# A change to a kernel

A Trainium2 kernel in Tile for eight cores. Each change is traced through the code before it is run; then its result is given, and at the end why.

## The inputs

From the reference program:

~~~python
kernel_name = 'mk_seq_preln_d1_jaxref_r8_56d71a'
_drawn_inputs = setup_float32
def setup_float32(seed: int=0):
    np.random.seed(seed)
    _w = jnp.asarray
    def _L0_attn_setup():
        import math
        import jax, jax.numpy as jnp
        import numpy as np
        B, T, H = (2, 256, 128)
        NH, WINDOW = (16, 32)
        HD = H // NH
        key = jax.random.key(0)
        ks = jax.random.split(key, 4)
        x = jax.random.normal(ks[0], (B, T, H), dtype=jnp.float32)
        W_qkv = jax.random.normal(ks[1], (H, 3 * H), dtype=jnp.float32) * (1.0 / math.sqrt(H))
        b_qkv = jnp.zeros((3 * H,), dtype=jnp.float32)
        W_out = jax.random.normal(ks[2], (H, H), dtype=jnp.float32) * (1.0 / math.sqrt(H))
        b_out = jnp.zeros((H,), dtype=jnp.float32)
        return {'x': x, 'W_qkv': W_qkv, 'b_qkv': b_qkv, 'W_out': W_out, 'b_out': b_out}
    _L0_attn_in = _L0_attn_setup()
    def _L0_ffn_setup():
        import jax, jax.numpy as jnp
        import numpy as np
        DIM = 128
        HID = 512
        E = 8
        TOPK = 2
        ALPHA = 2.0
        B, T = (1, 256)
        DOWN_SCALE = 0.01
        key = jax.random.key(0)
        ks = jax.random.split(key, 8)
        s = 1.0 / np.sqrt(DIM)
        sh = 1.0 / np.sqrt(HID)
        return {'x': jax.random.normal(ks[0], (B, T, DIM), jnp.float32), 'w_router': jax.random.uniform(ks[1], (DIM, E), jnp.float32, -s, s), 'w_up': jax.random.uniform(ks[2], (E - 1, DIM, HID), jnp.float32, -s, s), 'w_gate': jax.random.uniform(ks[3], (E - 1, DIM, HID), jnp.float32, -s, s), 'w_down': jax.random.normal(ks[4], (E - 1, HID, DIM), jnp.float32) * DOWN_SCALE, 'ws_up': jax.random.uniform(ks[5], (DIM, HID), jnp.float32, -s, s), 'ws_gate': jax.random.uniform(ks[6], (DIM, HID), jnp.float32, -s, s), 'ws_down': jax.random.normal(ks[7], (HID, DIM), jnp.float32) * DOWN_SCALE}
    _L0_ffn_in = _L0_ffn_setup()
    _d = {'L0_attn_x': _L0_attn_in['x'], 'L0_attn_W_qkv': _L0_attn_in['W_qkv'], 'L0_attn_b_qkv': _L0_attn_in['b_qkv'], 'L0_attn_W_out': _L0_attn_in['W_out'], 'L0_attn_b_out': _L0_attn_in['b_out'], 'L0_ffn_w_router': _L0_ffn_in['w_router'], 'L0_ffn_w_up': _L0_ffn_in['w_up'], 'L0_ffn_w_gate': _L0_ffn_in['w_gate'], 'L0_ffn_w_down': _L0_ffn_in['w_down'], 'L0_ffn_ws_up': _L0_ffn_in['ws_up'], 'L0_ffn_ws_gate': _L0_ffn_in['ws_gate'], 'L0_ffn_ws_down': _L0_ffn_in['ws_down']}
    _x0 = _d['L0_attn_x']
    _d['L0_attn_x'] = jax.random.normal(jax.random.fold_in(jax.random.key(0), 1), (8, 512, 128), dtype=_x0.dtype)
    del _x0
    return _d
def setup_float32(seed=0):
    import zlib
    import numpy as np
    out = dict(_drawn_inputs(seed))
    spreads = {'L0_attn_b_qkv': (0.0, 0.1), 'L0_attn_b_out': (0.0, 0.1)}
    factors = {'L0_ffn_w_router': 3.015,
     'L0_ffn_w_up': 2.869,
     'L0_ffn_w_gate': 2.977,
     'L0_ffn_w_down': 2.875}
    for name, (base, spread) in spreads.items():
        noise = np.random.default_rng([zlib.crc32(name.encode()), seed]).standard_normal(out[name].shape)
        drawn = base * np.exp(spread * noise) if base else spread * noise
        out[name] = jnp.asarray(drawn.astype(out[name].dtype))
    for name, factor in factors.items():
        out[name] = (out[name] * factor).astype(out[name].dtype)
    return out
def setup_inputs():
    return {k: jnp.asarray(v).astype(jnp.bfloat16) for k, v in setup_float32(0).items()}
~~~

## The kernel

This version passes the check below.

~~~python
import numpy as np
import ml_dtypes
import concourse.bass as bass
import concourse.tile as tile
from concourse import mybir
F32 = mybir.dt.float32
F16 = mybir.dt.float16
BF16 = mybir.dt.bfloat16
I32 = mybir.dt.int32
ACT = mybir.ActivationFunctionType
OP = mybir.AluOpType
AX = mybir.AxisListType
NEG = -1e30
def input_shard_spec():
    return {"L0_attn_x": (("core_a", "core_b", "hbm"), None, None)}
def _consts():
    p = np.arange(128)
    c = p // 32
    qq = p % 32
    k = np.arange(64)
    ident = np.eye(128)
    mask = np.where((k[None] >= qq[:, None] + 1) & (k[None] <= qq[:, None] + 32), 0.0, NEG)
    mask0 = np.where((k[None] >= 32) & (mask == 0.0), 0.0, NEG)
    irep = (qq[:, None] == np.arange(32)[None]).astype(np.float64)
    hm = ((qq[:, None] // 8) == np.arange(4)[None]).astype(np.float64)
    aneg = np.where((p % 8 == 0)[:, None], -1.0, 0.0) * np.ones((1, 64))
    tri = (p[:, None] >= p[None, :]).astype(np.float64)
    ones = np.ones((128, 128))
    iota = np.ones((128, 1)) * np.arange(256)[None]
    c16a = np.concatenate([ident, hm, aneg], axis=1).astype(np.float16)
    c16 = np.concatenate([tri, ones, iota], axis=1).astype(np.float16)
    cbf = np.concatenate([ident, mask, mask0, irep], axis=1).astype(ml_dtypes.bfloat16)
    return c16a, c16, cbf
def kernel(tc: tile.TileContext, ins: dict, outs: list) -> None:
    nc = tc.nc
    x = ins["L0_attn_x"]
    out = outs[0]
    c16a_np, c16_np, cbf_np = _consts()
    c16a_d = nc.inline_tensor(c16a_np, name="c16a")
    c16_d = nc.inline_tensor(c16_np, name="c16")
    cbf_d = nc.inline_tensor(cbf_np, name="cbf")
    from contextlib import ExitStack
    with ExitStack() as es:
        sb = es.enter_context(tc.tile_pool(name="sb", bufs=1))
        wk = es.enter_context(tc.tile_pool(name="wk", bufs=2))
        ps = es.enter_context(tc.tile_pool(name="ps", bufs=1, space=bass.MemoryType.PSUM))
        es_pro = ExitStack()
        ps_pro = es_pro.enter_context(tc.tile_pool(name="ps_pro", bufs=1, space=bass.MemoryType.PSUM))
        es_ms = ExitStack()
        es_ms.enter_context(tc.manual_schedule())
        ones32 = sb.tile([128, 16], F32, name="ones32")
        nc.vector.memset(ones32[:], 1.0)
        dummy = sb.tile([1, 2], F32, name="dummy")
        nc.scalar.activation(out=dummy[:, 0:1], in_=ones32[0:1, 0:1], func=ACT.Exp)
        xn_t = sb.tile([128, 2, 2, 128], BF16, name="x_nat")
        xr = x[0, :, :].rearrange("(h p j) d -> p h j d", h=2, p=128)
        nc.sync.dma_start(out=xn_t[:, 0, :, :], in_=xr[:, 0, :, :])
        c16a = sb.tile([128, c16a_np.shape[1]], F16, name="c16as")
        nc.scalar.dma_start(out=c16a[:], in_=c16a_d[:, :])
        nc.sync.dma_start(out=xn_t[:, 1, :, :], in_=xr[:, 1, :, :])
        wqkv = sb.tile([128, 384], BF16, name="wqkv")
        nc.sync.dma_start(out=wqkv[:], in_=ins["L0_attn_W_qkv"][:, :])
        cbf = sb.tile([128, cbf_np.shape[1]], BF16, name="cbfs")
        nc.scalar.dma_start(out=cbf[:], in_=cbf_d[:, :])
        bq3 = sb.tile([3, 128], BF16, name="bq3")
        nc.scalar.dma_start(out=bq3[:], in_=ins["L0_attn_b_qkv"][:].rearrange("(c p) -> c p", p=128))
        wout = sb.tile([128, 128], BF16, name="wout")
        nc.sync.dma_start(out=wout[:], in_=ins["L0_attn_W_out"][:, :])
        bo = sb.tile([128, 128], BF16, name="bo")
        nc.sync.dma_start(out=bo[:], in_=ins["L0_attn_b_out"][:].unsqueeze(0).to_broadcast([128, 128]))
        wr = sb.tile([128, 8], BF16, name="wr")
        nc.sync.dma_start(out=wr[:], in_=ins["L0_ffn_w_router"][:, :])
        c16 = sb.tile([128, c16_np.shape[1]], F16, name="c16s")
        nc.sync.dma_start(out=c16[:], in_=c16_d[:, :])
        wu = sb.tile([128, 8, 512], BF16, name="wu")
        wg = sb.tile([128, 8, 512], BF16, name="wg")
        wd = sb.tile([128, 8, 4, 128], BF16, name="wd")
        nc.sync.dma_start(out=wu[:, 7, :], in_=ins["L0_ffn_ws_up"][:, :])
        nc.sync.dma_start(out=wg[:, 7, :], in_=ins["L0_ffn_ws_gate"][:, :])
        for e in range(7):
            nc.sync.dma_start(out=wu[:, e, :], in_=ins["L0_ffn_w_up"][e, :, :])
            nc.sync.dma_start(out=wg[:, e, :], in_=ins["L0_ffn_w_gate"][e, :, :])
        nc.sync.dma_start(out=wd[:, 7, :, :], in_=ins["L0_ffn_ws_down"][:, :].rearrange("(j p) d -> p j d", p=128))
        for e in range(7):
            nc.sync.dma_start(out=wd[:, e, :, :], in_=ins["L0_ffn_w_down"][e, :, :].rearrange("(j p) d -> p j d", p=128))
        id16 = c16a[:, 0:128]
        hm = c16a[:, 128:132]
        aneg = c16a[:, 132:196]
        idbf = cbf[:, 0:128]
        mask = cbf[:, 128:192]
        mask0 = cbf[:, 192:256]
        irep = cbf[:, 256:288]
        tri16 = c16[:, 0:128]
        ones16 = c16[:, 128:256]
        iota16 = c16[:, 256:512]
        SC = 1.0 / np.sqrt(8.0)
        PE = nc.tensor
        mhalf = sb.tile([128, 2], F32, name="mhalf")
        nc.gpsimd.memset(mhalf[:], -0.5)
        zero = sb.tile([128, 256], BF16, name="zero")
        nc.vector.memset(zero[:], 0.0)
        xnT = sb.tile([128, 544], F16, name="xnT")
        nc.vector.memset(xnT[:, 0:32], 0.0)
        qT = sb.tile([128, 512], F16, name="qT")
        kT = sb.tile([128, 544], F16, name="kT")
        nc.vector.memset(kT[:, 0:32], 0.0)
        Qz = sb.tile([128, 4, 512], F16, name="Qz")
        Kz = sb.tile([128, 4, 544], F16, name="Kz")
        nc.vector.memset(Kz[:, :, 0:32], 0.0)
        VW = sb.tile([128, 8, 2, 16, 9], F16, name="VW")
        nc.gpsimd.memset(VW[:], 0.0)
        m16s = []
        for n in range(4):
            mt_ = sb.tile([128, 288], F16, name=f"m16_{n}")
            nc.vector.memset(mt_[:], 0.0)
            m16s.append(mt_)
        x1 = sb.tile([128, 4, 128], F32, name="x1")
        rgs, xn2s, xn2Ts, xss = [], [], [], []
        for hf in range(2):
            xn2s.append(sb.tile([128, 2, 128], F16, name=f"xn2_{hf}"))
            xn2Ts.append(sb.tile([128, 256], F16, name=f"xn2T_{hf}"))
            xss.append(sb.tile([128, 512], BF16, name=f"xs_{hf}"))
            rg = sb.tile([1, 18], I32, name=f"rg_{hf}")
            nc.vector.memset(rg[:, 15:16], -1)
            nc.vector.memset(rg[:, 16:17], 1)
            nc.vector.memset(rg[:, 17:18], 2)
            rgs.append(rg)
        mines = [sb.tile([128, 2, 128], BF16, name=f"mine{k}") for k in range(2)]
        everys = [sb.tile([128, 8, 256], BF16, name=f"every{k}") for k in range(2)]
        hmx = sb.tile([128, 4, 256], F16, name="hmx")
        bcol = sb.tile([128, 3], F32, name="bcol")
        bqs = sb.tile([128, 1], F32, name="bqs")
        xb = sb.tile([128, 4, 128], F32, name="xb")
        iota8 = sb.tile([128, 8], F32, name="iota8")
        T = {}
        def ln_stats(src, hf, nm):
            st = wk.tile([128, 2, 6], F32, name="st" + nm, tag="st" + nm)
            mv = T["mv" + nm, hf] = wk.tile([128, 2, 2], F32, name="mv" + nm, tag="mv" + nm)
            for k in range(2):
                nc.vector.bn_stats(out=st[:, k, :], in_=src[:, k, :])
            for k in range(2):
                nc.vector.bn_aggr(out=mv[:, k, :], in_=st[:, k, :])
            ve = wk.tile([128, 2], F32, name="ve" + nm, tag="ve" + nm)
            nc.vector.tensor_scalar(out=ve[:], in0=mv[:, :, 1], scalar1=1e-5, scalar2=None, op0=OP.add)
            rs = T["rs" + nm, hf] = wk.tile([128, 2], F32, name="rs" + nm, tag="rs" + nm)
            nc.gpsimd.tensor_tensor(out=rs[:], in0=ve[:], in1=mhalf[:], op=OP.pow)
        def ln_norm(src, dst, hf, nm):
            mv, rs = T["mv" + nm, hf], T["rs" + nm, hf]
            for k in range(2):
                nc.vector.tensor_scalar(out=dst[:, k, :], in0=src[:, k, :], scalar1=mv[:, k, 0:1],
                                        scalar2=rs[:, k:k + 1], op0=OP.subtract, op1=OP.mult)
        def warm(ap, n):
            for _ in range(n):
                nc.tensor.matmul(ap, lhsT=zero[:, 0:128], rhs=zero[:], start=True, stop=True)
        def p_bias():
            bps = ps.tile([128, 4], BF16, name="bps", tag="psA")
            nc.tensor.transpose(out=bps[:, 0:3], in_=bq3[:], identity=idbf[0:3, 0:3])
            nc.vector.tensor_copy(out=bcol[:], in_=bps[:, 0:3])
            nc.vector.tensor_scalar(out=bqs[:], in0=bcol[:, 0:1], scalar1=SC, scalar2=None, op0=OP.mult)
        def p_hmx():
            for g in range(4):
                nc.scalar.activation(out=hmx[:, g, :], in_=zero[:], func=ACT.Identity, bias=hm[:, g:g + 1])
        def p_norm(hf):
            xn = T["xn", hf] = wk.tile([128, 2, 128], F16, name="xn", tag="xn")
            ln_norm(xn_t[:, hf, :, :], xn, hf, "a")
        def p_T(hf):
            tp = ps.tile([128, 2, 128], F16, name="tp", tag="psA")
            for j in range(2):
                nc.tensor.transpose(out=tp[:, j, :], in_=T["xn", hf][:, j, :], identity=id16)
            nc.scalar.activation(out=xnT[:, 32 + 256 * hf:288 + 256 * hf].rearrange("d (p j) -> d j p", j=2), in_=tp[:],
                                 func=ACT.Copy)
        def p_qk(hf):
            ks = slice(32 + 256 * hf, 288 + 256 * hf)
            pk = T["pk", hf] = ps_pro.tile([128, 256], F32, name="pk", tag=f"pk{hf}")
            pq = T["pq", hf] = ps_pro.tile([128, 256], F32, name="pq", tag=f"pq{hf}")
            nc.tensor.matmul(pk[:], lhsT=wqkv[:, 128:256], rhs=xnT[:, ks], start=True, stop=True)
            nc.tensor.matmul(pq[:], lhsT=wqkv[:, 0:128], rhs=xnT[:, ks], start=True, stop=True)
        def p_q(hf):
            nc.scalar.activation(out=qT[:, 256 * hf:256 * hf + 256], in_=T["pq", hf][:], func=ACT.Identity,
                                 bias=bqs[:], scale=SC)
        def p_k(hf):
            ks = slice(32 + 256 * hf, 288 + 256 * hf)
            nc.vector.tensor_scalar(out=kT[:, ks], in0=T["pk", hf][:], scalar1=bcol[:, 1:2], scalar2=None, op0=OP.add)
        def p_kz(hf, part=None):
            lo, n = (0, 256) if part is None else (128 * part, 128)
            ks = slice(32 + 256 * hf + lo, 32 + 256 * hf + lo + n)
            nc.vector.tensor_tensor(out=Kz[:, :, ks], in0=kT[:, ks].unsqueeze(1).to_broadcast([128, 4, n]),
                                    in1=hmx[:, :, 0:n], op=OP.mult)
        def p_qz(hf):
            cs = slice(256 * hf, 256 * hf + 256)
            nc.gpsimd.tensor_tensor(out=Qz[:, :, cs], in0=qT[:, cs].unsqueeze(1).to_broadcast([128, 4, 256]), in1=hmx[:],
                                    op=OP.mult)
        def p_v(hf):
            pv = ps.tile([128, 4, 16, 8], F32, name="pv", tag="psA")
            for p4 in range(4):
                base = xnT[:, 64 * (4 * hf + p4):64 * (4 * hf + p4) + 96]
                for par in range(2):
                    nc.tensor.matmul(pv[64 * par:64 * par + 64, p4, :, :].rearrange("p a b -> p (a b)"),
                                     lhsT=base[:, 32 * par:32 * par + 64], rhs=wqkv[:, 256:384], start=True, stop=True)
            T["pv", hf] = pv
        def p_vwd(hf):
            pv = T["pv", hf]
            nc.vector.tensor_copy(out=VW[0:64, 4 * hf:4 * hf + 4, 0, :, 0:8], in_=pv[0:64])
        def p_vwa(hf):
            pv = T["pv", hf]
            nc.scalar.activation(out=VW[64:128, 4 * hf:4 * hf + 4, 1, :, 0:8], in_=pv[64:128], func=ACT.Copy)
        Ss, Ts, Mzs, PTs, Os = {}, {}, {}, {}, {}
        def scores(i, rp):
            u = Ss[i, rp] = ps_att.tile([128, 2, 512], F32, name="U", tag="U")
            for c in range(4):
                b = 4 * i + c
                mk = mask0 if b == 0 else mask
                for rl in range(2):
                    rr = slice(64 * rp + 32 * rl, 64 * rp + 32 * rl + 32)
                    o = u[32 * c:32 * c + 32, rl, 0:256].rearrange("p (g k) -> p g k", g=4)
                    nc.tensor.matmul(o, lhsT=qT[rr, 32 * b:32 * b + 32], rhs=Kz[rr, :, 32 * b:32 * b + 64],
                                     start=True, stop=False, tile_position=(rr.start, 32 * c))
                    nc.tensor.matmul(o, lhsT=irep[rr, :], rhs=mk[rr, :].unsqueeze(1).to_broadcast([32, 4, 64]),
                                     start=False, stop=True, tile_position=(rr.start, 32 * c))
        def rowmax(i, rp):
            m = m16s[2 * (i % 2) + rp]
            nc.vector.tensor_reduce(out=m[:, 0:288].rearrange("p (g x) -> p g x", x=72)[:, :, 0:64].rearrange(
                "p g (r y) -> p r g y", y=32)[:, :, :, 0], in_=Ss[i, rp][:, :, 0:256].rearrange("p r (g k) -> p r g k", g=4),
                axis=AX.X, op=OP.max)
        def maxT(i, rp):
            u = Ss[i, rp]
            hp = slice(64 * rp, 64 * rp + 64)
            for g in range(4):
                nc.tensor.matmul(u[hp, g // 2, 128 * (g % 2):128 * (g % 2) + 128],
                                 lhsT=m16s[2 * (i % 2) + rp][:, 64 * g:64 * g + 64], rhs=id16, start=True, stop=True,
                                 tile_position=(0, 64 * rp))
            mz = Mzs[i, rp] = wk.tile([128, 4, 128], F16, name="Mz", tag=f"Mz{rp}")
            nc.scalar.activation(out=mz[hp, :, :].rearrange("p (b g) q -> p b (g q)", b=2), in_=u[hp, :, 0:256], func=ACT.Copy)
        def scoresT(i, rp):
            u = Ss[i, rp]
            if (i // 2) not in PTs:
                PTs[i // 2] = wk.tile([128, 2, 4, 2, 4, 32], F16, name="PT", tag="PT")
            for prl in range(2):
                for par in range(2):
                    c = 2 * prl + par
                    b = 4 * i + c
                    mk = mask0 if b == 0 else mask
                    for rl in range(2):
                        rr = slice(64 * rp + 32 * rl, 64 * rp + 32 * rl + 32)
                        o = u[64 * par:64 * par + 64, rl, 256 + 128 * prl:384 + 128 * prl].rearrange("p (g q) -> p g q", g=4)
                        tp_ = (rr.start, 64 * par)
                        nc.tensor.matmul(o, lhsT=kT[rr, 32 * b:32 * b + 64], rhs=Qz[rr, :, 32 * b:32 * b + 32],
                                         start=True, stop=False, tile_position=tp_)
                        nc.tensor.matmul(o, lhsT=mk[rr, :], rhs=irep[rr, :].unsqueeze(1).to_broadcast([32, 4, 32]),
                                         start=False, stop=False, tile_position=tp_)
                        nc.tensor.matmul(o, lhsT=aneg[rr, :], rhs=Mzs[i, rp][rr, :, 32 * c:32 * c + 32],
                                         start=False, stop=True, tile_position=tp_)
            nc.scalar.activation(out=PTs[i // 2][:, i % 2, 2 * rp:2 * rp + 2, :, :, :].rearrange("p r a g q -> p r (a g q)"),
                                 in_=u[:, :, 256:512], func=ACT.Exp)
        def pv_(i):
            hf, il = i // 2, i % 2
            if il == 0:
                Os[hf] = ps.tile([128, 2, 16, 9], F32, name="O", tag="psB")
            for a in range(2):
                p4 = 2 * il + a
                for h in range(16):
                    nc.tensor.matmul(Os[hf][32 * p4:32 * p4 + 32, :, h, :],
                                     lhsT=PTs[hf][:, il, h // 4, a, h % 4, :],
                                     rhs=VW[:, 4 * hf + p4, :, h, :], start=True, stop=True, tile_position=(0, 32 * p4))
        def t_norm(hf):
            O = Os[hf]
            rec = wk.tile([128, 2, 16], F32, name="rec", tag="rec")
            nc.vector.reciprocal(out=rec[:], in_=O[:, :, :, 8])
            On = T["On", hf] = wk.tile([128, 2, 16, 8], F16, name="On", tag="On")
            nc.vector.tensor_tensor(out=On[:].rearrange("p a h d -> p (a h) d"),
                                    in0=O[:, :, :, 0:8].rearrange("p a h d -> p (a h) d"),
                                    in1=rec[:].rearrange("p a h -> p (a h)").unsqueeze(2).to_broadcast([128, 32, 8]),
                                    op=OP.mult)
        def t_T(hf):
            ot = ps.tile([128, 2, 128], F16, name="ot", tag="ps" + "AB"[hf])
            for par in range(2):
                nc.tensor.transpose(out=ot[:, par, :], in_=T["On", hf][:, par, :, :].rearrange("p h d -> p (h d)"), identity=id16)
            OT = T["OT", hf] = wk.tile([128, 256], F16, name="OT", tag="OT")
            nc.scalar.activation(out=OT[:].rearrange("f (a b q) -> f b a q", a=4, b=2),
                                 in_=ot[:].rearrange("f b (a q) -> f b a q", a=4), func=ACT.Identity, bias=bcol[:, 2:3])
        def t_out(hf):
            op_ = ps.tile([128, 2, 128], F32, name="op", tag="ps" + "AB"[hf])
            for j in range(2):
                nc.tensor.matmul(op_[:, j, :], lhsT=T["OT", hf][:].rearrange("f (p j) -> f j p", j=2)[:, j, :], rhs=wout[:],
                                 start=True, stop=True)
            T["op", hf] = op_
        def t_x1(hf):
            op_ = T["op", hf]
            nc.vector.tensor_tensor(out=x1[:, 2 * hf:2 * hf + 2, :], in0=op_[:], in1=xb[:, 2 * hf:2 * hf + 2, :], op=OP.add)
            ln_stats(x1[:, 2 * hf:2 * hf + 2, :], hf, "b")
        def t_xn2(hf):
            ln_norm(x1[:, 2 * hf:2 * hf + 2, :], xn2s[hf], hf, "b")
        def t_tp2(hf):
            tp2 = ps.tile([128, 2, 128], F16, name="tp2", tag="ps" + "AB"[hf])
            for j in range(2):
                nc.tensor.transpose(out=tp2[:, j, :], in_=xn2s[hf][:, j, :], identity=id16)
            nc.scalar.activation(out=xn2Ts[hf][:], in_=tp2[:].rearrange("d j p -> d (j p)"), func=ACT.Copy)
            nc.scalar.activation(out=xss[hf][:, 0:256], in_=tp2[:].rearrange("d j p -> d (j p)"), func=ACT.Copy)
        def r_top(hf):
            lg = ps.tile([128, 2, 8], F32, name="lg", tag="ps" + "AB"[hf])
            for j in range(2):
                nc.tensor.matmul(lg[:, j, :], lhsT=xn2Ts[hf][:, 128 * j:128 * j + 128], rhs=wr[:], start=True, stop=True)
            mx = wk.tile([128, 2, 8], F32, name="mx", tag="mx")
            ix = wk.tile([128, 2, 8], mybir.dt.uint32, name="ix", tag="ix")
            for j in range(2):
                nc.vector.max(out=mx[:, j, :], in_=lg[:, j, :])
            for j in range(2):
                nc.vector.max_index(out=ix[:, j, :], in_max=mx[:, j, :], in_values=lg[:, j, :])
            oh = T["oh", hf] = wk.tile([128, 8, 2], F16, name="oh", tag="oh")
            nc.vector.tensor_tensor(out=oh[:].rearrange("p e j -> p j e"), in0=iota8[:].unsqueeze(1).to_broadcast([128, 2, 8]),
                                    in1=ix[:, :, 0:1].to_broadcast([128, 2, 8]), op=OP.is_equal)
            ls = T["ls", hf] = wk.tile([128, 2, 8], F32, name="ls", tag="ls")
            nc.vector.tensor_tensor(out=ls[:], in0=lg[:], in1=mx[:, :, 0:1].to_broadcast([128, 2, 8]), op=OP.subtract)
        def r_slots(hf):
            oh = T["oh", hf]
            TR = ps.tile([128, 2, 16], F32, name="TR", tag="ps" + "AB"[hf])
            ohf = oh[:].rearrange("p e j -> p (e j)")
            nc.tensor.matmul(TR[:, 0, :], lhsT=ones16, rhs=ohf, start=True, stop=True)
            nc.tensor.matmul(TR[:, 1, :], lhsT=tri16, rhs=ohf, start=True, stop=True)
            incl = wk.tile([128, 8, 2], F32, name="incl", tag="incl")
            nc.vector.tensor_tensor_scan(out=incl[:].rearrange("p e j -> p (e j)"), data0=ones32[:], data1=TR[:, 0, :],
                                         initial=0.0, op0=OP.mult, op1=OP.add)
            rg = rgs[hf]
            cnt = wk.tile([1, 8], F32, name="cnt", tag="cnt")
            st = wk.tile([1, 8], F32, name="st_", tag="st_")
            g1 = wk.tile([1, 8], F32, name="g1", tag="g1")
            st2 = wk.tile([1, 8], F32, name="st2", tag="st2")
            posr = wk.tile([128, 8, 2], F32, name="posr", tag="posr")
            posm = wk.tile([128, 8, 2], F32, name="posm", tag="posm")
            pos = T["pos", hf] = wk.tile([128, 2], F32, name="pos", tag="pos")
            perm = wk.tile([128, 2, 256], F16, name="perm", tag="perm")
            nc.vector.tensor_reduce(out=cnt[:], in_=TR[0:1, 0, :].rearrange("p (e j) -> p e j", j=2), axis=AX.X, op=OP.add)
            nc.vector.tensor_tensor(out=posr[:].rearrange("p e j -> p (e j)"), in0=incl[:].rearrange("p e j -> p (e j)"),
                                    in1=TR[:, 1, :], op=OP.subtract)
            nc.vector.tensor_tensor(out=st[:], in0=incl[0:1, :, 1], in1=cnt[:], op=OP.subtract)
            nc.vector.tensor_tensor(out=posm[:], in0=posr[:], in1=oh[:], op=OP.mult)
            nc.vector.tensor_scalar(out=g1[:], in0=cnt[:], scalar1=1.0, scalar2=None, op0=OP.min)
            nc.vector.tensor_scalar(out=rg[:, 0:8], in0=cnt[:], scalar1=1.0, scalar2=None, op0=OP.max)
            nc.vector.tensor_reduce(out=pos[:], in_=posm[:].rearrange("p e j -> p j e"), axis=AX.X, op=OP.add)
            nc.vector.scalar_tensor_tensor(out=st2[:], in0=st[:], scalar=255.0, in1=g1[:], op0=OP.add, op1=OP.mult)
            nc.vector.tensor_scalar(out=perm[:, 0, :], in0=iota16, scalar1=pos[:, 0:1], scalar2=None, op0=OP.is_equal)
            nc.vector.tensor_scalar(out=rg[:, 8:15], in0=st2[:, 0:7], scalar1=1.0, scalar2=None, op0=OP.add)
            nc.vector.tensor_scalar(out=perm[:, 1, :], in0=iota16, scalar1=pos[:, 1:2], scalar2=None, op0=OP.is_equal)
            T["perm", hf] = perm
        def r_xp(hf):
            perm = T["perm", hf]
            xp = ps.tile([128, 256], F32, name="xp", tag="ps" + "AB"[hf])
            for j in range(2):
                nc.tensor.matmul(xp[:], lhsT=xn2s[hf][:, j, :], rhs=perm[:, j, :], start=(j == 0), stop=(j == 1))
            nc.scalar.activation(out=xss[hf][:, 256:512], in_=xp[:], func=ACT.Copy)
        def r_regs(hf):
            rg = rgs[hf]
            _, vals = nc.values_load_multi_w_load_instructions(
                rg[:], engines=[mybir.EngineType.PE], min_val=-1, max_val=512,
                skip_runtime_bounds_check_because="counts and starts of 256 slots, at most 511 by construction")
            vm1, v1, v2 = vals[15], vals[16], vals[17]
            sr = [PE.shape_register(8 * hf + i) for i in range(8)]
            shp = [[(v1, vals[e]), (vals[8 + e], v2), (v1, v1), (v1, v1)] for e in range(7)]
            shp.append([(vm1, vals[7]), (v1, v1), (v1, v1), (v1, v1)])
            PE.move_shape(sr[4:8], shp[4:8])
            PE.move_shape(sr[0:4], shp[0:4])
            T["sr", hf] = sr
        def r_soft(hf):
            th = wk.tile([128, 16], F32, name="th", tag="th")
            nc.scalar.activation(out=th[:], in_=T["ls", hf][:].rearrange("p j e -> p (j e)"), func=ACT.Tanh, scale=0.5)
            den = wk.tile([128, 16], F32, name="den", tag="den")
            nc.scalar.activation(out=den[:], in_=th[:], func=ACT.Copy, scale=-1.0, bias=1.0)
            T["den", hf] = den
        def r_soft2(hf):
            rden = wk.tile([128, 16], F32, name="rden", tag="rden")
            nc.vector.reciprocal(out=rden[:], in_=T["den", hf][:])
            esum = wk.tile([128, 2], F32, name="esum", tag="esum")
            nc.vector.tensor_reduce(out=esum[:], in_=rden[:].rearrange("p (j e) -> p j e", j=2), axis=AX.X, op=OP.add)
            es4 = wk.tile([128, 2], F32, name="es4", tag="es4")
            nc.vector.tensor_scalar(out=es4[:], in0=esum[:], scalar1=-4.0, scalar2=None, op0=OP.add)
            p2 = T["p2", hf] = wk.tile([128, 2], F32, name="p2", tag="p2")
            nc.vector.reciprocal(out=p2[:], in_=es4[:])
        def r_soft3(hf):
            p2 = T["p2", hf]
            permp = wk.tile([128, 2, 256], BF16, name="permp", tag="permp")
            for j in range(2):
                nc.vector.tensor_scalar(out=permp[:, j, :], in0=iota16, scalar1=T["pos", hf][:, j:j + 1], scalar2=p2[:, j:j + 1],
                                        op0=OP.is_equal, op1=OP.mult)
            T["permp", hf] = permp
        def r_soft4(hf):
            permp = T["permp", hf]
            ptp = ps.tile([128, 2, 256], BF16, name="ptp", tag="ps" + "AB"[hf])
            for j in range(2):
                for sblk in range(2):
                    nc.tensor.transpose(out=ptp[:, sblk, 128 * j:128 * j + 128],
                                        in_=permp[:, j, 128 * sblk:128 * sblk + 128], identity=idbf)
            permT = T["permT", hf] = wk.tile([128, 2, 256], BF16, name="permT", tag="permT")
            nc.scalar.activation(out=permT[:], in_=ptp[:], func=ACT.Copy)
        def rev(ap):
            return ap[:, ::-1]
        def f_chunk(hf, c):
            sr, xs = T["sr", hf], xss[hf]
            if c == 0:
                T["h", hf] = wk.tile([128, 4, 512], BF16, name="h", tag="h")
            h = T["h", hf]
            G = ps_f.tile([128, 512], F32, name="G", tag="G")
            U = ps_f.tile([128, 512], F32, name="Up", tag="Up")
            for m in range(2):
                W = wg if m == 0 else wu
                bank = (G, U)[m][:]
                nc.tensor.matmul(rev(bank[:, 256:512]).shape_from_register(sr[7]), lhsT=W[:, 7, 128 * c:128 * c + 128],
                                 rhs=rev(zero[:]).shape_from_register(sr[7]), start=True, stop=True)
                for e in range(7):
                    nc.tensor.matmul(bank.shape_from_register(sr[e]), lhsT=W[:, e, 128 * c:128 * c + 128],
                                     rhs=xs[:].shape_from_register(sr[e]), start=True, stop=True)
                nc.tensor.matmul(bank[:, 0:256], lhsT=W[:, 7, 128 * c:128 * c + 128], rhs=xs[:, 0:256], start=True, stop=True)
            sg = wk.tile([128, 512], BF16, name="sg", tag="sg")
            nc.scalar.activation(out=sg[:], in_=G[:], func=ACT.Silu)
            T["gu", hf, c] = (sg, U)
        def f_h(hf, c):
            h = T["h", hf]
            sg, U = T["gu", hf, c]
            nc.vector.tensor_tensor(out=h[:, c, :], in0=sg[:], in1=U[:], op=OP.mult)
        def f_down(hf, c):
            sr, h = T["sr", hf], T["h", hf]
            if c == 0:
                yT = T["yT", hf] = ps_f.tile([128, 512], F32, name="yT", tag="yT", bufs=1)
                T["po", hf] = ps_f.tile([128, 2, 128], F32, name="po", tag="po", bufs=1)
                nc.tensor.matmul(rev(yT[:, 256:512]).shape_from_register(sr[7]), lhsT=wd[:, 7, 0, :],
                                 rhs=rev(zero[:]).shape_from_register(sr[7]), start=True, stop=False, skip_group_check=True)
            yT, po = T["yT", hf], T["po", hf]
            for e in range(7):
                nc.tensor.matmul(yT[:].shape_from_register(sr[e]), lhsT=wd[:, e, c, :],
                                 rhs=h[:, c, :].shape_from_register(sr[e]), start=False, stop=(c == 3), skip_group_check=True)
            for j in range(2):
                nc.tensor.matmul(po[:, j, :], lhsT=h[:, c, 128 * j:128 * j + 128], rhs=wd[:, 7, c, :],
                                 start=(c == 0 and j == 0), stop=False, skip_group_check=True)
        def f_out(hf):
            yT, po = T["yT", hf], T["po", hf]
            ysT = wk.tile([128, 256], BF16, name="ysT", tag="ysT")
            nc.scalar.activation(out=ysT[:], in_=yT[:, 256:512], func=ACT.Copy)
            yp = ps.tile([128, 2, 128], BF16, name="yp", tag="ps" + "AB"[hf])
            for sblk in range(2):
                nc.tensor.transpose(out=yp[:, sblk, :], in_=ysT[:, 128 * sblk:128 * sblk + 128], identity=idbf)
            ys = wk.tile([128, 2, 128], BF16, name="ys", tag="ys")
            nc.vector.tensor_copy(out=ys[:], in_=yp[:])
            for j in range(2):
                for sblk in range(2):
                    nc.tensor.matmul(po[:, j, :], lhsT=T["permT", hf][:, sblk, 128 * j:128 * j + 128], rhs=ys[:, sblk, :],
                                     start=False, stop=(sblk == 1), skip_group_check=True)
            nc.vector.tensor_tensor(out=mines[hf][:], in0=po[:], in1=x1[:, 2 * hf:2 * hf + 2, :], op=OP.add)
        wrm = ps.tile([128, 512], F32, name="wrm", tag="psB")
        def w_(k):
            warm(wrm[:, 0:256], k)
        def send(hf):
            ev, mn = everys[hf], mines[hf]
            with tc.collective(replica_groups=[list(range(8))], shared_outs=[ev[:]], sems=1) as cc:
                (recv,) = cc.sems
                cc.remote_dma_broadcast_einops(ev[:], mn[:].rearrange("p k d -> p (k d)"), remote_sem=recv, repeat="R p f -> S p R f")
                cc.wait_inc(recv, 16, acquire=[ev[:]])
        def store(hf):
            for k in range(2):
                eng = (nc.sync, nc.scalar)[k]
                eng.dma_start(out=out[4 * k:4 * k + 4, 256 * hf:256 * hf + 256, :].rearrange("r (p j) d -> p r (j d)", p=128),
                              in_=everys[hf][:, 4 * k:4 * k + 4, :])
        w_(18)
        p_hmx()
        ln_stats(xn_t[:, 0, :, :], 0, "a")
        ln_stats(xn_t[:, 1, :, :], 1, "a")
        nc.gpsimd.memset(VW[0:64, :, 0, :, 8:9], 1.0)
        nc.gpsimd.memset(VW[64:128, :, 1, :, 8:9], 1.0)
        p_norm(0); p_T(0)
        p_bias(); p_norm(1)
        w_(3)
        p_qk(0); p_q(0); p_k(0); p_T(1); p_kz(0, 0); p_qz(0)
        p_v(0)
        p_qk(1); p_q(1)
        w_(4)
        es_pro.close()
        es_att = ExitStack()
        ps_att = es_att.enter_context(tc.tile_pool(name="ps_att", bufs=3, space=bass.MemoryType.PSUM))
        U = [(i, rp) for i in range(4) for rp in range(2)]
        def unit_top(n):
            scores(*U[n]); rowmax(*U[n])
        scores(*U[0]); p_k(1); rowmax(*U[0])
        scores(*U[1]); p_kz(0, 1); rowmax(*U[1])
        p_qz(1)
        w_(6)
        maxT(*U[0])
        maxT(*U[1]); w_(2); unit_top(2); w_(2); scoresT(*U[0])
        p_kz(1); p_vwa(0)
        nc.gpsimd.tensor_tensor(out=xb[:], in0=xn_t[:].rearrange("p h j d -> p (h j) d"),
                                in1=bo[:].unsqueeze(1).to_broadcast([128, 4, 128]), op=OP.add)
        w_(2); maxT(*U[2]); w_(2); unit_top(3); w_(2); scoresT(*U[1])
        p_vwd(0)
        w_(2); maxT(*U[3]); unit_top(4); scoresT(*U[2]); pv_(0); p_v(1)
        nc.vector.tensor_copy(out=iota8[:], in_=iota16[:, 0:8])
        p_vwd(1)
        maxT(*U[4]); p_vwa(1); unit_top(5); scoresT(*U[3])
        maxT(*U[5]); unit_top(6); scoresT(*U[4]); pv_(1)
        t_norm(0)
        maxT(*U[6]); unit_top(7); scoresT(*U[5]); t_T(0)
        maxT(*U[7]); scoresT(*U[6]); t_out(0); t_x1(0); pv_(2)
        scoresT(*U[7])
        nc.scalar.activation(out=dummy[:, 1:2], in_=ones32[0:1, 0:1], func=ACT.Silu)
        t_xn2(0); t_tp2(0)
        pv_(3); t_norm(1); t_T(1); r_top(0); t_out(1); r_slots(0); t_x1(1); r_xp(0); r_regs(0)
        r_soft(0)
        es_att.close()
        ps_f = es.enter_context(tc.tile_pool(name="ps_f", bufs=2, space=bass.MemoryType.PSUM))
        t_xn2(1)
        f_chunk(0, 0); t_tp2(1); f_h(0, 0); f_chunk(0, 1)
        r_top(1); f_h(0, 1); f_down(0, 0); r_slots(1); f_chunk(0, 2); r_xp(1)
        r_regs(1)
        f_h(0, 2); r_soft2(0); r_soft3(0); f_down(0, 1); f_chunk(0, 3); f_h(0, 3); r_soft4(0); f_down(0, 2)
        f_chunk(1, 0); r_soft(1); f_h(1, 0); f_down(0, 3); f_out(0); send(0); f_chunk(1, 1); f_h(1, 1); f_down(1, 0); r_soft2(1); r_soft3(1)
        f_chunk(1, 2); f_h(1, 2); f_down(1, 1); r_soft4(1); f_chunk(1, 3); f_h(1, 3); f_down(1, 2); f_down(1, 3)
        f_out(1)
        send(1)
        store(0)
        store(1)
        es_ms.close()
~~~

## The check

Each version is built for the chip and then run in the instruction-level simulator with its race detector on. The run must end, and the outputs must be finite and agree with the reference within bounds. A version can fail by a data race, a semaphore race, a deadlock, NaN or inf, wrong values, a read of memory that it has not written, or a refusal by the build. The simulator fills memory that was never written with NaN and refuses most reads of bytes that still belong to an earlier tile. Tile gives a tile its slot at its first write; tiles of one tag take their slots in the order in which the code first writes them, while other ready work may be reordered; a deadlock over slots is found when the kernel is built. The race detector takes semaphore waits and drains, with what follows from them, as order. Queue order serves between TensorE's matmuls and transposes, except in the row-tile case below; on another engine it does not order a compute instruction's write after an earlier compute instruction's read, whatever the distance. It also counts as data races, when nothing orders them, two engines on one PSUM bank and 32-partition quadrant, reads included; two matmuls from different row tiles of one tiling mode into one bank and quadrant; and two Pool instructions in which different Q7 cores both read or both write the same 16 partitions, the cores being counted from each operand's start partition. A wait on an engine's compute instruction covers its earlier compute instructions. Most reads of SBUF or PSUM bytes last written under another tensor's name are refused, padding included.

## Change 1, to the kernel above

~~~diff
--- before.py
+++ after.py
@@ -44,6 +44,8 @@
         sb = es.enter_context(tc.tile_pool(name="sb", bufs=1))
         wk = es.enter_context(tc.tile_pool(name="wk", bufs=2))
         ps = es.enter_context(tc.tile_pool(name="ps", bufs=1, space=bass.MemoryType.PSUM))
+        es_s0 = ExitStack()
+        ps_s0 = es_s0.enter_context(tc.tile_pool(name="ps_s0", bufs=1, space=bass.MemoryType.PSUM))
         es_pro = ExitStack()
         ps_pro = es_pro.enter_context(tc.tile_pool(name="ps_pro", bufs=1, space=bass.MemoryType.PSUM))
         es_ms = ExitStack()
@@ -110,8 +112,8 @@
         VW = sb.tile([128, 8, 2, 16, 9], F16, name="VW")
         nc.gpsimd.memset(VW[:], 0.0)
         m16s = []
-        for n in range(4):
-            mt_ = sb.tile([128, 288], F16, name=f"m16_{n}")
+        for n in range(2):
+            mt_ = sb.tile([128, 544], F16, name=f"m16_{n}")
             nc.vector.memset(mt_[:], 0.0)
             m16s.append(mt_)
         x1 = sb.tile([128, 4, 128], F32, name="x1")
@@ -204,54 +206,59 @@
         def p_vwa(hf):
             pv = T["pv", hf]
             nc.scalar.activation(out=VW[64:128, 4 * hf:4 * hf + 4, 1, :, 0:8], in_=pv[64:128], func=ACT.Copy)
-        Ss, Ts, Mzs, PTs, Os = {}, {}, {}, {}, {}
-        def scores(i, rp):
-            u = Ss[i, rp] = ps_att.tile([128, 2, 512], F32, name="U", tag="U")
-            for c in range(4):
-                b = 4 * i + c
-                mk = mask0 if b == 0 else mask
-                for rl in range(2):
-                    rr = slice(64 * rp + 32 * rl, 64 * rp + 32 * rl + 32)
-                    o = u[32 * c:32 * c + 32, rl, 0:256].rearrange("p (g k) -> p g k", g=4)
-                    nc.tensor.matmul(o, lhsT=qT[rr, 32 * b:32 * b + 32], rhs=Kz[rr, :, 32 * b:32 * b + 64],
-                                     start=True, stop=False, tile_position=(rr.start, 32 * c))
-                    nc.tensor.matmul(o, lhsT=irep[rr, :], rhs=mk[rr, :].unsqueeze(1).to_broadcast([32, 4, 64]),
-                                     start=False, stop=True, tile_position=(rr.start, 32 * c))
-        def rowmax(i, rp):
-            m = m16s[2 * (i % 2) + rp]
-            nc.vector.tensor_reduce(out=m[:, 0:288].rearrange("p (g x) -> p g x", x=72)[:, :, 0:64].rearrange(
-                "p g (r y) -> p r g y", y=32)[:, :, :, 0], in_=Ss[i, rp][:, :, 0:256].rearrange("p r (g k) -> p r g k", g=4),
-                axis=AX.X, op=OP.max)
-        def maxT(i, rp):
-            u = Ss[i, rp]
-            hp = slice(64 * rp, 64 * rp + 64)
-            for g in range(4):
-                nc.tensor.matmul(u[hp, g // 2, 128 * (g % 2):128 * (g % 2) + 128],
-                                 lhsT=m16s[2 * (i % 2) + rp][:, 64 * g:64 * g + 64], rhs=id16, start=True, stop=True,
-                                 tile_position=(0, 64 * rp))
-            mz = Mzs[i, rp] = wk.tile([128, 4, 128], F16, name="Mz", tag=f"Mz{rp}")
-            nc.scalar.activation(out=mz[hp, :, :].rearrange("p (b g) q -> p b (g q)", b=2), in_=u[hp, :, 0:256], func=ACT.Copy)
-        def scoresT(i, rp):
-            u = Ss[i, rp]
-            if (i // 2) not in PTs:
-                PTs[i // 2] = wk.tile([128, 2, 4, 2, 4, 32], F16, name="PT", tag="PT")
-            for prl in range(2):
-                for par in range(2):
-                    c = 2 * prl + par
+        Ss, Mzs, PTs, Os = {}, {}, {}, {}
+        def scores(i):
+            u = Ss[i] = (ps_s0 if i % 2 == 0 else ps_att).tile([128, 2, 512], F32, name="S", tag="S")
+            for rp in range(2):
+                if rp == 1:
+                    nc.tensor.drain()
+                for c in range(4):
                     b = 4 * i + c
                     mk = mask0 if b == 0 else mask
                     for rl in range(2):
                         rr = slice(64 * rp + 32 * rl, 64 * rp + 32 * rl + 32)
-                        o = u[64 * par:64 * par + 64, rl, 256 + 128 * prl:384 + 128 * prl].rearrange("p (g q) -> p g q", g=4)
-                        tp_ = (rr.start, 64 * par)
-                        nc.tensor.matmul(o, lhsT=kT[rr, 32 * b:32 * b + 64], rhs=Qz[rr, :, 32 * b:32 * b + 32],
-                                         start=True, stop=False, tile_position=tp_)
-                        nc.tensor.matmul(o, lhsT=mk[rr, :], rhs=irep[rr, :].unsqueeze(1).to_broadcast([32, 4, 32]),
-                                         start=False, stop=False, tile_position=tp_)
-                        nc.tensor.matmul(o, lhsT=aneg[rr, :], rhs=Mzs[i, rp][rr, :, 32 * c:32 * c + 32],
-                                         start=False, stop=True, tile_position=tp_)
-            nc.scalar.activation(out=PTs[i // 2][:, i % 2, 2 * rp:2 * rp + 2, :, :, :].rearrange("p r a g q -> p r (a g q)"),
-                                 in_=u[:, :, 256:512], func=ACT.Exp)
+                        o = u[32 * c:32 * c + 32, rl, 256 * rp:256 * rp + 256].rearrange("p (g k) -> p g k", g=4)
+                        nc.tensor.matmul(o, lhsT=qT[rr, 32 * b:32 * b + 32], rhs=Kz[rr, :, 32 * b:32 * b + 64],
+                                         start=True, stop=False, tile_position=(rr.start, 32 * c))
+                        nc.tensor.matmul(o, lhsT=irep[rr, :], rhs=mk[rr, :].unsqueeze(1).to_broadcast([32, 4, 64]),
+                                         start=False, stop=True, tile_position=(rr.start, 32 * c))
+        def rowmax(i):
+            m = m16s[i % 2]
+            o = m[:].rearrange("p (g x) -> p g x", x=136)[:, :, 0:128].rearrange("p g (s r y) -> p r s g y", s=2, r=2)[:, :, :, :, 0]
+            nc.vector.tensor_reduce(out=o, in_=Ss[i][:].rearrange("p r (s g k) -> p r s g k", s=2, g=4), axis=AX.X, op=OP.max)
+        def maxT(i):
+            u = Ss[i]
+            for g in range(4):
+                nc.tensor.matmul(u[:, 0, 128 * g:128 * g + 128], lhsT=m16s[i % 2][:, 128 * g:128 * g + 128], rhs=id16,
+                                 start=True, stop=True)
+            mz = Mzs[i] = wk.tile([128, 4, 128], F16, name="Mz", tag="Mz")
+            nc.scalar.activation(out=mz[:].rearrange("p g q -> p (g q)"), in_=u[:, 0, :], func=ACT.Copy)
+        def scoresT(i):
+            u = ps_att.tile([128, 2, 512], F32, name="T", tag="T")
+            if (i // 2) not in PTs:
+                PTs[i // 2] = wk.tile([128, 2, 4, 2, 4, 32], F16, name="PT", tag="PT")
+            for rp in range(2):
+                if rp == 1:
+                    nc.tensor.drain()
+                for prl in range(2):
+                    for par in range(2):
+                        c = 2 * prl + par
+                        b = 4 * i + c
+                        mk = mask0 if b == 0 else mask
+                        for rl in range(2):
+                            rr = slice(64 * rp + 32 * rl, 64 * rp + 32 * rl + 32)
+                            cc = 256 * rp + 128 * prl
+                            o = u[64 * par:64 * par + 64, rl, cc:cc + 128].rearrange("p (g q) -> p g q", g=4)
+                            tp_ = (rr.start, 64 * par)
+                            nc.tensor.matmul(o, lhsT=kT[rr, 32 * b:32 * b + 64], rhs=Qz[rr, :, 32 * b:32 * b + 32],
+                                             start=True, stop=False, tile_position=tp_)
+                            nc.tensor.matmul(o, lhsT=mk[rr, :], rhs=irep[rr, :].unsqueeze(1).to_broadcast([32, 4, 32]),
+                                             start=False, stop=False, tile_position=tp_)
+                            nc.tensor.matmul(o, lhsT=aneg[rr, :], rhs=Mzs[i][rr, :, 32 * c:32 * c + 32],
+                                             start=False, stop=True, tile_position=tp_)
+            nc.scalar.activation(
+                out=PTs[i // 2][:, i % 2, :, :, :, :].rearrange("p (s r) a g q -> p r s (a g q)", s=2),
+                in_=u[:].rearrange("p r (s x) -> p r s x", s=2), func=ACT.Exp)
         def pv_(i):
             hf, il = i // 2, i % 2
             if il == 0:
@@ -464,44 +471,39 @@
         ln_stats(xn_t[:, 1, :, :], 1, "a")
         nc.gpsimd.memset(VW[0:64, :, 0, :, 8:9], 1.0)
         nc.gpsimd.memset(VW[64:128, :, 1, :, 8:9], 1.0)
-        p_norm(0); p_T(0)
-        p_bias(); p_norm(1)
+        p_norm(0); p_T(0); p_norm(1)
         w_(3)
-        p_qk(0); p_q(0); p_k(0); p_T(1); p_kz(0, 0); p_qz(0)
+        p_qk(0); p_bias(); p_q(0); p_k(0); p_T(1); p_kz(0, 0); p_qz(0)
         p_v(0)
+        w_(3)
+        scores(0)
         p_qk(1); p_q(1)
+        p_kz(0, 1); p_k(1)
         w_(4)
         es_pro.close()
         es_att = ExitStack()
-        ps_att = es_att.enter_context(tc.tile_pool(name="ps_att", bufs=3, space=bass.MemoryType.PSUM))
-        U = [(i, rp) for i in range(4) for rp in range(2)]
-        def unit_top(n):
-            scores(*U[n]); rowmax(*U[n])
-        scores(*U[0]); p_k(1); rowmax(*U[0])
-        scores(*U[1]); p_kz(0, 1); rowmax(*U[1])
+        ps_att = es_att.enter_context(tc.tile_pool(name="ps_att", bufs=1, space=bass.MemoryType.PSUM))
+        rowmax(0); w_(4); scores(1)
+        p_vwa(0)
+        maxT(0)
         p_qz(1)
-        w_(6)
-        maxT(*U[0])
-        maxT(*U[1]); w_(2); unit_top(2); w_(2); scoresT(*U[0])
-        p_kz(1); p_vwa(0)
+        rowmax(1)
+        w_(3); scoresT(0)
+        p_kz(1); p_vwd(0); p_v(1)
         nc.gpsimd.tensor_tensor(out=xb[:], in0=xn_t[:].rearrange("p h j d -> p (h j) d"),
                                 in1=bo[:].unsqueeze(1).to_broadcast([128, 4, 128]), op=OP.add)
-        w_(2); maxT(*U[2]); w_(2); unit_top(3); w_(2); scoresT(*U[1])
-        p_vwd(0)
-        w_(2); maxT(*U[3]); unit_top(4); scoresT(*U[2]); pv_(0); p_v(1)
+        maxT(1); scores(2); rowmax(2); scoresT(1); pv_(0)
         nc.vector.tensor_copy(out=iota8[:], in_=iota16[:, 0:8])
-        p_vwd(1)
-        maxT(*U[4]); p_vwa(1); unit_top(5); scoresT(*U[3])
-        maxT(*U[5]); unit_top(6); scoresT(*U[4]); pv_(1)
+        p_vwd(1); p_vwa(1)
+        maxT(2); scores(3); rowmax(3); scoresT(2); pv_(1)
         t_norm(0)
-        maxT(*U[6]); unit_top(7); scoresT(*U[5]); t_T(0)
-        maxT(*U[7]); scoresT(*U[6]); t_out(0); t_x1(0); pv_(2)
-        scoresT(*U[7])
+        maxT(3); t_T(0); scoresT(3); t_out(0); t_x1(0); pv_(2)
         nc.scalar.activation(out=dummy[:, 1:2], in_=ones32[0:1, 0:1], func=ACT.Silu)
         t_xn2(0); t_tp2(0)
         pv_(3); t_norm(1); t_T(1); r_top(0); t_out(1); r_slots(0); t_x1(1); r_xp(0); r_regs(0)
         r_soft(0)
         es_att.close()
+        es_s0.close()
         ps_f = es.enter_context(tc.tile_pool(name="ps_f", bufs=2, space=bass.MemoryType.PSUM))
         t_xn2(1)
         f_chunk(0, 0); t_tp2(1); f_h(0, 0); f_chunk(0, 1)
~~~

### Trace

1. Hunks in order.
- A PSUM pool `ps_s0` (bufs=1) opens before `ps_pro`.
- `m16s` becomes two tiles of [128, 544] F16 instead of four of 288.
- `scores`, `rowmax`, `maxT` and `scoresT` work on a whole `i`. They use a two-bank tile tag `S` (even i in `ps_s0`, odd i in `ps_att`) and a two-bank tag `T` in `ps_att`. `nc.tensor.drain()` stands between the rp halves, and `Mz` gets one tag.
- The schedule is reordered: `p_bias` after `p_qk(0)`, `scores(0)` before `es_pro.close()`, `p_k(1)` before it too. `ps_att` has bufs=1, and `es_s0.close()` is added.

2. PSUM space. `ps` holds psA and psB, 2 banks. `ps_s0` holds [128,2,512] F32 = 4096 B, 2 banks. `ps_pro` holds pk0, pq0, pk1 and pq1, 4 banks. The sum is 8. After the close, `ps_att` holds S (2) and T (2): 2+2+4 = 8. Later `ps_f` takes G and Up twice plus yT and po = 6, with `ps` 8, after both closes. The closes nest: pro, then att, then s0. Space fits.

3. Name binding. `(ps_s0 if i % 2 == 0 else ps_att)` runs at `scores(0)` before `ps_att` is assigned. The conditional evaluates only `ps_s0` for i = 0. The first odd call, `scores(1)`, follows the assignment. Local `cc` in `scoresT` does not touch the `cc` of `send`. No remaining line uses the removed list `U`.

4. Row tiles in `scores`. Bank `rl` receives row tile 32·rl (rp=0) and 64+32·rl (rp=1) in the same quadrant c. Is that two row tiles in one bank and quadrant? Yes, for example rows 0 and 64 both into bank 0, quadrant 0. The Trainium skill's PSUM page says different row tiles may not access one bank at once and software must order them. Here `if rp == 1: nc.tensor.drain()` stands between; a drain waits for the engine to go idle, and the check counts drains as order. Within one rp, rl=0 uses row 0 or 64 into bank 0 and rl=1 uses 32 or 96 into bank 1, so no bank sees two row tiles.

5. Row tiles in `scoresT`. Output `u[64*par.., rl, 256*rp+128*prl ..]` puts row tiles 0 and 64 in bank 0, and 32 and 96 in bank 1, again split by the drain. T(i+1) reuses T(i)'s slot only after Exp has read it, so a wait stands between T(i) rp=1 and T(i+1) rp=0. S(2) after S(0) is parted by rowmax and the Copy. `maxT` uses all 128 rows and waits on rowmax's output.

6. Accumulation bits. A `start=True` of rp=1 clears bits in bank rl for the quadrants written. Does that damage rp=0? Its groups there have already ended (`stop=True`), and the skill's PSUM page says only bits are cleared, not data. `maxT`'s four starts in bank 0 touch disjoint columns with no accumulation. Harmless.

7. `rowmax` layout. 544 = 4·136. The output index is 136g+64s+32r, in the order p r s g, shape [128,2,2,4]. The input is [128,2,2,4,64] from bank r, column 256s+64g+k, which matches `scores`' column `256*rp` with s=rp, r=rl. The input has four free dims; the SBUF page gives a 4-D element layout beside a separate channel count, and r, s, g also merge evenly (512, 256, 64). The output has three free steps: 32, 64, 136.

8. `maxT` windows. Window g starts at 128g, so the element sits at 8g+64s+32r: g=0 gives 0, 32, 64, 96; g=1 gives 8 to 104; g=3 gives 24 to 120. All are under 128, so no block spills over. Other columns are zero from the memset of all 544. Output partition 64rp+32rl+8g holds head g's maximum. `aneg[rr,:]` has -1 at p%8==0, so in column group g only row 8g contributes: -max of that head. The Copy fills all of `mz`, so `Mzs[i][rr,...]` reads written bytes.

9. Exp layout. `u` is [p, r, s, 256] with x = (prl, g, q). The PT side is "(s r) a g q -> r s (a g q)", index 2s+r = 2rp+rl = h//4, a = prl. `pv_` reads `PTs[hf][:, il, h // 4, a, h % 4, :]`, which agrees. Coverage of T: par 2×64 partitions, rl 2 banks, rp·prl 4×128 columns; all is written. S likewise: c 4×32, rl, rp 2×256.

10. Inputs before use.
- `scores(0)` reads Kz columns 0..159: zeros to 31, then `p_kz(0,0)` 32..159; qT 0..127 from `p_q(0)`.
- `scores(1)` reads 128..287; `p_kz(0,1)` wrote 160..287 earlier.
- `scores(2)` starts at 256 and `scores(3)` ends at 543; `p_kz(1)` precedes both, after `p_k(1)`.
- `scoresT(0)` and `scoresT(1)` need Qz from `p_qz(0)`; `scoresT(2)` needs `p_qz(1)`, issued earlier. `bqs` and `bcol` come from `p_bias` before `p_q(0)` and `p_k(0)`.

11. Slots and deadlock. psA first writes: tp0, bps, tp1, pv0, pv1, ot0. Is every release earlier? tp0's Copy precedes `p_bias`; bps's DVE reads in `p_bias` precede `p_T(1)`; tp1's Copy precedes `p_v(0)`; `p_vwa(0)` and `p_vwd(0)` both precede `p_v(1)`; `p_vwd(1)` and `p_vwa(1)` precede `t_T(0)`. psB: the last `w_(3)` precedes `scoresT(0)` and hence O in `pv_(0)`; `t_norm(0)` precedes `pv_(2)`. S(2) follows maxT(0), and S(3) follows maxT(1). pk and pq readers all precede `es_pro.close()`. No instruction waits on a later one.

12. `m16s` reuse. rowmax(2) writes `m16s[0]` after maxT(0) read it; rowmax(3) follows maxT(1). Tile puts a wait on each such write after read. `Mz` with two buffers: Mz(2) takes Mz(0)'s slot after scoresT(0), which is written earlier.

13. VW for `pv_(0)`: `p_vwa(0)` and `p_vwd(0)` precede it. `pv_(2)` follows both hf=1 copies. PSUM reads of pv use partitions 0-63 on DVE and 64-127 on ACT, different quadrants.

14. Weighing. No fault follows from the printed lines. The riskiest new access is the rp=1 matmuls writing the same bank and quadrant as the rp=0 row tile; `nc.tensor.drain()` closes it, provided it keeps its written place under `tc.manual_schedule()`, whose body is not printed. If it did not, a data race would come first; next in risk is the wider reduce pattern. The forecast is a pass.

Verdict before the run: it passes the check (chance of passing: 83 in 100).

### Result

The version passed the check.

## Why change 1 passed

A near version deadlocked:

~~~text
concourse.bass_interp.DeadlockException: Deadlock detected!
Tile O_545 (needed by I-546, InstMatmult from kernel.py::269) is waiting for a slot of tag 'psB' of pool 'ps' (bufs=1); all of that tag's slots are held by wrm_203.
If the tiles on a line above must be live at the same time, raise bufs= for their tag or give some of them another tag.
Core 0, ins I-547, InstMatmult from kernel.py::269 deadlocked waiting for instruction I-546, InstMatmult from kernel.py::269 to start in instruction I-547
Core 0, ins I-548, InstMatmult from kernel.py::269 deadlocked waiting for instruction I-547, InstMatmult from kernel.py::269 to start in instruction I-548
[cut]
~~~

From that version to this one:

~~~diff
--- before.py
+++ after.py
@@ -212,5 +212,5 @@
             for rp in range(2):
                 if rp == 1:
-                    w_(1)
+                    nc.tensor.drain()
                 for c in range(4):
                     b = 4 * i + c
@@ -240,5 +240,5 @@
             for rp in range(2):
                 if rp == 1:
-                    w_(1)
+                    nc.tensor.drain()
                 for prl in range(2):
                     for par in range(2):
~~~

Two things must hold where the halves `rp=0` and `rp=1` now share one tile. Row tiles 0 and 64 write the same bank and quadrant, as do 32 and 96. The Trainium skill's PSUM page leaves their ordering to software, and the check counts it as a data race. `nc.tensor.drain()` parts them, since the check takes drains as order. In the kernel before the change, each `rp` had its own `U` tile.

The separator must also not keep `wrm` alive. `wrm` and `O` share tag `psB` with one slot. In the passing version the last warm-up is the `w_(3)` before `scoresT(0)`, so `wrm` is free before `pv_(0)` first writes `O`.

The near version put `w_(1)` at both drain places. After `pv_(0)` the code still calls `scores(3)`, `scoresT(2)` and `scoresT(3)`, each of which would write `wrm` again. Its message says `O_545` waits for a `psB` slot "held by wrm_203", needed by matmul I-546; counted from the diff's line numbers, `kernel.py::269` is the matmul in `pv_`, and `pv_(0)` is the first to write an `O`. The later `w_(1)` matmuls stand behind I-546 on TensorE, so `wrm` cannot be released. The rule comes from the message and from Tile's slot order. A drain writes no tile. Whether `w_(1)` would have ordered the row tiles was not shown, since the build stopped first, and no version without a separator was run; that the halves need one rests on the check's rule.

The trace in hindsight. The forecast was right. Steps 4 and 5 decided it for the shared banks, with the drain as the closing line. Step 11 decided it for slots: "the last `w_(3)` precedes `scoresT(0)` and hence O in `pv_(0)`" is exactly the condition the near version broke. 

Step 14 rested partly on a guess, that the drain "keeps its written place" under `tc.manual_schedule()`, whose body is not printed. The result settles this for the simulator's race detector, and the doubt about the wider reduce pattern for the build and the simulator's values. Neither was run on a chip. Step 11 did not say that the drain, unlike a warm-up matmul, touches no tile of `psB`.

To carry over. When two row-tile groups of one tiling mode are merged into one PSUM bank and quadrant, check that a drain or wait parts them. Check also that the separator writes no tile whose single-slot tag another tile needs before that tile's last use.
